# Pacing of the final combine and normalisation steps against the last shared-expert groups in the tail of the timetable

A Trainium2 kernel in raw Bass, reviewed for correctness before it was run.

## The reference

~~~python
import numpy as np
import jax
import jax.numpy as jnp
def _softmax(x, axis=-1):
    return jax.nn.softmax(x, axis=axis)
def _gelu(x):
    return jax.nn.gelu(x, approximate=True)
def _silu(x):
    return jax.nn.silu(x)
def _sigmoid(x):
    return jax.nn.sigmoid(x)
def _layernorm(x, axis=-1, eps=1e-05):
    m = jnp.mean(x, axis=axis, keepdims=True)
    v = jnp.var(x, axis=axis, keepdims=True)
    return (x - m) / jnp.sqrt(v + eps)
def _scatter_add(tgt, idx, src, axis=0):
    return tgt.at[idx].add(src)
def _segment_sum(src, seg, n):
    return jax.ops.segment_sum(src, seg, n)
kernel_name = 'mk_sandwich_d1_jaxref_r4_d6cbc8'
def setup_inputs(seed: int=0):
    np.random.seed(seed)
    _w = jnp.asarray
    def _L0_attn_setup():
        import jax, jax.numpy as jnp
        import numpy as np
        B, T, D, N, R = (2, 512, 256, 16, 64)
        key = jax.random.key(seed)
        ks = jax.random.split(key, 8)
        sc = 0.02
        return {'x': jax.random.normal(ks[0], (B, T, D), jnp.float32), 'W_in': jax.random.normal(ks[1], (2 * D, D), jnp.float32) * sc, 'conv_w': jax.random.normal(ks[2], (D, 3), jnp.float32) * sc, 'W_x': jax.random.normal(ks[3], (R + 2 * N, D), jnp.float32) * sc, 'W_dt': jax.random.normal(ks[4], (D, R), jnp.float32) * sc, 'b_dt': jnp.ones((D,), jnp.float32), 'A_log': jnp.full((D, N), -2.0, jnp.float32), 'D_param': jnp.ones((D,), jnp.float32), 'W_C': jax.random.normal(ks[5], (D, N), jnp.float32) * sc, 'W_out': jax.random.normal(ks[6], (D, D), jnp.float32) * sc}
    _L0_attn_in = _L0_attn_setup()
    def _L0_ffn_setup():
        import jax, jax.numpy as jnp
        import numpy as np
        TOP_K = 2
        key = jax.random.key(seed)
        ks = jax.random.split(key, 6)
        B, S, H, F, E = (4, 512, 256, 1024, 8)
        x = jax.random.normal(ks[0], (B, S, H), dtype=jnp.float32)
        gate_w = jax.random.normal(ks[1], (E, H), dtype=jnp.float32) * 0.02
        W1 = jax.random.normal(ks[2], (E, H, F), dtype=jnp.float32) * (1.0 / np.sqrt(H))
        b1 = jnp.zeros((E, F), dtype=jnp.float32)
        W2 = jax.random.normal(ks[3], (E, F, H), dtype=jnp.float32) * (1.0 / np.sqrt(F))
        b2 = jnp.zeros((E, H), dtype=jnp.float32)
        sW1 = jax.random.normal(ks[4], (H, F), dtype=jnp.float32) * (1.0 / np.sqrt(H))
        sb1 = jnp.zeros((F,), dtype=jnp.float32)
        sW2 = jax.random.normal(ks[5], (F, H), dtype=jnp.float32) * (1.0 / np.sqrt(F))
        sb2 = jnp.zeros((H,), dtype=jnp.float32)
        return {'x': x, 'gate_w': gate_w, 'W1': W1, 'b1': b1, 'W2': W2, 'b2': b2, 'sW1': sW1, 'sb1': sb1, 'sW2': sW2, 'sb2': sb2}
    _L0_ffn_in = _L0_ffn_setup()
    _d = {'L0_attn_x': _L0_attn_in['x'], 'L0_attn_W_in': _L0_attn_in['W_in'], 'L0_attn_conv_w': _L0_attn_in['conv_w'], 'L0_attn_W_x': _L0_attn_in['W_x'], 'L0_attn_W_dt': _L0_attn_in['W_dt'], 'L0_attn_b_dt': _L0_attn_in['b_dt'], 'L0_attn_A_log': _L0_attn_in['A_log'], 'L0_attn_D_param': _L0_attn_in['D_param'], 'L0_attn_W_C': _L0_attn_in['W_C'], 'L0_attn_W_out': _L0_attn_in['W_out'], 'L0_ffn_gate_w': _L0_ffn_in['gate_w'], 'L0_ffn_W1': _L0_ffn_in['W1'], 'L0_ffn_b1': _L0_ffn_in['b1'], 'L0_ffn_W2': _L0_ffn_in['W2'], 'L0_ffn_b2': _L0_ffn_in['b2'], 'L0_ffn_sW1': _L0_ffn_in['sW1'], 'L0_ffn_sb1': _L0_ffn_in['sb1'], 'L0_ffn_sW2': _L0_ffn_in['sW2'], 'L0_ffn_sb2': _L0_ffn_in['sb2']}
    _x0 = _d['L0_attn_x']
    _d['L0_attn_x'] = jax.random.normal(jax.random.fold_in(jax.random.key(seed), 1), (4, 1024, 256), dtype=_x0.dtype)
    del _x0
    return _d
def reference(L0_attn_x, L0_attn_W_in, L0_attn_conv_w, L0_attn_W_x, L0_attn_W_dt, L0_attn_b_dt, L0_attn_A_log, L0_attn_D_param, L0_attn_W_C, L0_attn_W_out, L0_ffn_gate_w, L0_ffn_W1, L0_ffn_b1, L0_ffn_W2, L0_ffn_b2, L0_ffn_sW1, L0_ffn_sb1, L0_ffn_sW2, L0_ffn_sb2):
    def _L0_attn_ref(x, W_in, conv_w, W_x, W_dt, b_dt, A_log, D_param, W_C, W_out):
        import jax, jax.numpy as jnp
        import numpy as np
        B, T, D, N, R = (2, 512, 256, 16, 64)
        xz = jnp.einsum('btd,ed->bte', x, W_in)
        xc, z = jnp.split(xz, 2, axis=-1)
        xp = jnp.pad(xc, ((0, 0), (1, 1), (0, 0)))
        xconv = xp[:, :-2] * conv_w[:, 0] + xp[:, 1:-1] * conv_w[:, 1] + xp[:, 2:] * conv_w[:, 2]
        xs = jax.nn.silu(xconv)
        x_dbl = jnp.einsum('btd,ed->bte', xs, W_x)
        dt_param = x_dbl[..., :R]
        Bp = x_dbl[..., R:R + N]
        Cp = x_dbl[..., R + N:]
        dt = jax.nn.softplus(dt_param @ W_dt.T + b_dt) + 1e-05
        A_disc = jnp.exp(-jnp.exp(A_log)[None, None] * dt[..., None])
        Bx = Bp[:, :, None, :] * dt[..., None] * xs[..., None]
        C = Cp @ W_C.T
        def step(s, inp):
            A_t, Bx_t = inp
            s = A_t * s + Bx_t
            return (s, s.sum(-1))
        s0 = jnp.zeros((x.shape[0], D, N), x.dtype)
        _, ssum = jax.lax.scan(step, s0, (A_disc.transpose(1, 0, 2, 3), Bx.transpose(1, 0, 2, 3)))
        ssum = ssum.transpose(1, 0, 2)
        y = C * ssum + D_param * xs
        return jnp.einsum('btd,ed->bte', y, W_out) * jax.nn.silu(z)
    def _L0_ffn_ref(x, gate_w, W1, b1, W2, b2, sW1, sb1, sW2, sb2):
        import jax, jax.numpy as jnp
        import numpy as np
        TOP_K = 2
        B, S, H = x.shape
        E = gate_w.shape[0]
        x_flat = x.reshape(-1, H)
        logits = x_flat @ gate_w.T
        probs = jax.nn.softmax(logits.astype(jnp.float32), axis=-1)
        top_w, sel = jax.lax.top_k(probs, TOP_K)
        top_w = top_w / jnp.sum(top_w, axis=-1, keepdims=True)
        combine = jnp.sum(jax.nn.one_hot(sel, E, dtype=top_w.dtype) * top_w[..., None], axis=1)
        combine = combine.astype(x.dtype)
        h = jax.nn.gelu(jnp.einsum('th,ehf->tef', x_flat, W1) + b1[None], approximate=False)
        y = jnp.einsum('tef,efh->teh', h, W2) + b2[None]
        out = jnp.einsum('teh,te->th', y, combine)
        sh = jax.nn.gelu(x_flat @ sW1 + sb1, approximate=False)
        out = out + sh @ sW2 + sb2
        return out.reshape(B, S, H)
    x = L0_attn_x
    x = x + _layernorm(_L0_attn_ref(_layernorm(x, axis=-1), L0_attn_W_in, L0_attn_conv_w, L0_attn_W_x, L0_attn_W_dt, L0_attn_b_dt, L0_attn_A_log, L0_attn_D_param, L0_attn_W_C, L0_attn_W_out), axis=-1)
    x = x + _layernorm(_L0_ffn_ref(_layernorm(x, axis=-1), L0_ffn_gate_w, L0_ffn_W1, L0_ffn_b1, L0_ffn_W2, L0_ffn_b2, L0_ffn_sW1, L0_ffn_sb1, L0_ffn_sW2, L0_ffn_sb2), axis=-1)
    return x
_drawn_inputs = setup_inputs
def setup_inputs(seed=0):
    import zlib
    import numpy as np
    out = dict(_drawn_inputs(seed))
    spreads = {'L0_attn_b_dt': (1.0, 0.6),
     'L0_attn_A_log': (-2.0, 0.6),
     'L0_attn_D_param': (1.0, 0.2),
     'L0_ffn_b1': (0.0, 0.1),
     'L0_ffn_b2': (0.0, 0.1),
     'L0_ffn_sb1': (0.0, 0.1),
     'L0_ffn_sb2': (0.0, 0.1)}
    factors = {'L0_attn_W_x': 50.436, 'L0_attn_W_dt': 64.0, 'L0_attn_W_C': 47.309}
    for name, (base, spread) in spreads.items():
        noise = np.random.default_rng([zlib.crc32(name.encode()), seed]).standard_normal(out[name].shape)
        drawn = base * np.exp(spread * noise) if base else spread * noise
        out[name] = jnp.asarray(drawn.astype(out[name].dtype))
    for name, factor in factors.items():
        out[name] = (out[name] * factor).astype(out[name].dtype)
    return out
~~~

## The kernel before

This version passed the check below.

Parts that the change does not touch are left out, as marked.

~~~python
import itertools
from contextlib import ExitStack
import concourse.bass as bass
from concourse import mybir
T, D, F, E, NB, TB = 4096, 256, 1024, 8, 4, 1024
NC, TC = 8, 512
NTOK = T // 128
NR = NC // 2
TILES = [-(-(4 * TC * (r + 1) - E * 255) // 256) for r in range(NR)]
NT = TILES[-1]
NHALF = (2 * T - 256 * NT + E * 127) // 128
NHALF += NHALF % 2
NDUO = NHALF // 2
NUNIT = NT + NHALF
LROWS = E * (T // 128) + NHALF
MOST = max(NHALF, *(b - a for a, b in zip([0] + TILES, TILES)))
CI, CT, CO, CM8, CBASE, CFIRST, CIOTA, CMH, CEP = 0, 128, 256, 384, 392, 400, 408, 432, 440
CW = 441
AHEAD = 8
NA, NS = 9, 7
NY = 3
FIRST_POST, LAST_POST, FIRST_PREP, LAST_PREP = 0, 29, 0, 25
LATE = 5
NGEN, NALL = 5, 8
SBUF_END = 229376
def routed_order():
    order = [("t", m) for m in range(TILES[-2])]
    tiles, duos = [("t", m) for m in range(TILES[-2], NT)], [("d", m) for m in range(NDUO)]
    while tiles or duos:
        order += tiles[:1] + duos[:1]
        tiles, duos = tiles[1:], duos[1:]
    return order
ROUTED = routed_order()
def round_of(group):
    kind, m = group
    return NR - 1 if kind == "d" else next(r for r in range(NR) if m < TILES[r])
def units(group):
    kind, m = group
    return [m] if kind == "t" else [NT + 2 * m, NT + 2 * m + 1]
def columns(group):
    kind, m = group
    first = 2 * m if kind == "t" else 2 * NT + 2 * m
    return [first, first + 1]
def timetable():
    rows, groups, agenda = [], [], []
    use, posted, open_uses = itertools.count(), set(), set()
    now, room_for, listed = [0], [NGEN], [0]
    def say(*row):
# ... lines 49 to 81 left out
    def prep(i):
# ... lines 83 to 95 left out
        say("conv", i, 1)
        say("z_out", i, 0, z0)
        yield
        say("z_out", i, 1, z1)
        yield
        say("silu", i)
        yield
        yield
        d, p, t0, t1 = (next(use) for _ in range(4))
        say("dtc", i, d)
        yield
        say("bp", i, p)
        say("dtc_out", i, d)
        yield
        say("bp_out", i, p)
        yield
        say("dt", i, 0, t0)
        say("mid", i)
        yield
        say("dt", i, 1, t1)
        say("dt_out", i, 0, t0)
        say("mid_out", i)
        yield
        say("low", i)
        say("dt_out", i, 1, t1)
        yield
        say("softplus", i, t0, t1)
        say("low_out", i)
        yield
        if i + 1 < NC:
            say("load_x", i + 1)
        say("dt_sum", i, 0, t0)
        say("dt_sum", i, 1, t1)
        say("u", i)
        yield
    decayed = [0]
    def decay_until(m):
        while decayed[0] < min(m, 32 * NC):
            say("decay", *divmod(decayed[0], 32))
            decayed[0] += 1
    def main(i):
        if i == 0:
            say("spread", 0, 0)
        for k in range(32):
            m = 32 * i + k
            decay_until(m + AHEAD + 1 if k > LAST_PREP else min(m + AHEAD + 1, 32 * i + 32))
            if k % 2 == 0 and m + 2 < 32 * NC:
                say("spread", *divmod(m // 2 + 1, 16))
            if k % 2 == 0:
                say("mult", i, k // 2)
            say("scan", i, k)
            yield
    def post(i):
        late = i == NC - 1
        c0, c1, w0, w1 = (next(use) for _ in range(4))
        say("load_xr", i)
        say("cmat", i, 0, c0)
        yield
        say("cmat", i, 1, c1)
        say("ymul", i, 0, c0)
        yield
        say("ymul", i, 1, c1)
        say("yadd", i, 0, c0)
        yield
        say("yadd", i, 1, c1)
        yield
        say("wout", i, 0, w0)
        yield
        say("wout", i, 1, w1)
        yield
        say("gated", i, 0, w0)
        yield
        say("gated", i, 1, w1)
        yield from normalised(2, i, late)
        say("residual", i, late)
        yield
        if not late:
            yield
            yield
            yield
        say("store_x1", i, late)
        yield from normalised(3, i, late)
        later(1, "store_xn", i)
        yield from crossed("nT", i)
        yield
        g = next(use)
        say("logit", i, g)
        yield
        say("lg_out", i, g)
        posted.add(i)
        if i < LATE:
            waiting_s.extend([("s", i, 0), ("s", i, 1)])
        yield
    def route(r):
        while 2 * r + 1 not in posted:
            yield
        yield
        say("top2", r)
        yield
        say("soft", r)
        g = next(use)
        say("count", r, g)
        yield
        yield
        say("weigh", r)
        say("place", r, g)
        yield
        for n in range(16):
            say("table", r, n)
            if n == 2:
                say("select", r)
            elif n == 5 and r == NR - 1:
                say("select", NR)
            if r < NR - 1 or n % 2:
                yield
        yield
        for m in range(TILES[r - 1] if r else 0, TILES[r]):
            say("ids", m)
        if r == NR - 1:
            for m in range(NHALF):
                say("ids", NT + m)
        for _ in range(4):
            yield
        listed[0] = TILES[r] if r < NR - 1 else len(ROUTED)
    waiting_s = []
    late_s = [("s", i, q) for i in range(LATE, NC) for q in range(2)]
    taken = [0]
    turned, upped, downed = [0], set(), set()
    fetched = {"gather": 0, "w1": 0, "w2": 0}
    order = [u for group in ROUTED for u in units(group)]
    slots = {"w1": [0, 1], "w2": [0, 1]}
    holder = {"w1": {}, "w2": {}}
    ready_at = {}
    def fetch():
        n = fetched["gather"]
        if n < min(listed[0], turned[0] + 2):
            say("gather", n)
            ready_at["rows", n] = now[0] + 4
            fetched["gather"] += 1
        most = sum(len(units(group)) for group in ROUTED[:listed[0]])
        for w, done in (("w1", upped), ("w2", downed)):
            n = fetched[w]
            if n < most:
                slot = slots[w][0]
                before = holder[w].get(slot)
                if before is None or before in done:
                    say("fetch", w, order[n], slot, before)
                    slots[w].append(slots[w].pop(0))
                    holder[w][slot] = order[n]
                    ready_at[w, order[n]] = now[0] + 5
                    fetched[w] += 1
    def ready(n):
        return (n < listed[0] and all(now[0] >= ready_at.get(key, 1 << 30)
                                      for key in [("rows", n), ("w1", units(ROUTED[n])[0])]))
    def take(group):
        groups.append(group)
        return len(groups) - 1
    def up(n, direct):
        held = None
        for u in range(4):
            yield from room(2)
            g = next(use)
            say("up", n, u, g)
            if held:
                say("up_out", *held)
            held = (n, u, g, direct)
            if groups[n][0] == "d" and u == 1:
                upped.add(units(groups[n])[0])
            yield
        say("up_out", *held)
        if groups[n][0] != "s":
            upped.add(units(groups[n])[-1])
    def down(n, direct):
        yield from room(2)
        g = next(use)
        for p in range(4):
            say("down", n, p, g)
            yield
        if direct:
            say("down_out", n, g)
        else:
            later(3, "down_out", n, g)
        if groups[n][0] != "s":
            downed.update(units(groups[n]))
            later(2 if direct else 5, "scatter", n)
        elif groups[n][1] < LATE:
            later(2 if direct else 5, "store", n)
    def turn(s):
        yield from room(2)
        g = next(use)
        say("turn", s, g)
        yield
        if room_for[0] == NGEN:
            yield
        say("turn_out", s, g)
        turned[0] += 1
    def pairs():
        while True:
            two = []
            for _ in range(2):
                tile = ready(taken[0]) and ROUTED[taken[0]][0] == "t"
                if tile and (not waiting_s or two):
                    two.append(take(ROUTED[taken[0]]))
                    taken[0] += 1
                    yield from turn(taken[0] - 1)
                    yield
                elif waiting_s:
                    two.append(take(waiting_s.pop(0)))
                else:
                    break
                yield from up(two[-1], False)
            if not two:
                if ended[0]:
                    return
                yield
                continue
            for n in two:
                say("gelu", n, n == two[-1])
            for _ in range(3):
                yield
            for n in two:
                yield from down(n, False)
            if ended[0]:
                return
    ended = [False]
    def direct():
        def pick():
            if waiting_s:
                group = waiting_s.pop(0)
            elif ready(taken[0]):
                group = ROUTED[taken[0]]
                taken[0] += 1
            elif taken[0] == len(ROUTED) and late_s:
                group = late_s.pop(0)
            else:
                return None
            if group[0] != "s":
                yield from turn(taken[0] - 1)
            return take(group)
        behind, n = None, None
        while True:
            if n is None:
                n = yield from pick()
            if n is None:
                if behind is not None:
                    yield from down(behind, True)
                    behind = None
                elif not late_s:
                    return
                else:
                    yield
                continue
            yield from up(n, True)
            following = yield from pick()
            if behind is not None:
                yield from down(behind, True)
            behind, n = n, following
    def part(side, n):
        for _ in range(n):
            next(side, None)
    def length(gen):
        n = sum(1 for _ in gen)
        rows.clear()
        posted.clear()
        open_uses.clear()
        waiting_s.clear()
        agenda.clear()
        return n
    n_prep, n_post = length(prep(1)), length(post(1))
    use = itertools.count()
    beside = pairs()
    routing = (step for r in range(NR) for step in route(r))
    for _ in prep(0):
        pass
    for i in range(NC):
        ahead = prep(i + 1) if i + 1 < NC else iter(())
        behind = post(i - 1) if i else iter(())
        done_post = done_prep = 0
        for k, _ in enumerate(main(i)):
            tick()
            if k >= FIRST_POST:
                want = min(n_post, -(-n_post * (k + 1 - FIRST_POST) // (LAST_POST + 1 - FIRST_POST)))
                part(behind, want - done_post)
                done_post = max(want, done_post)
            if k >= FIRST_PREP:
                want = min(n_prep, -(-n_prep * (k + 1 - FIRST_PREP) // (LAST_PREP + 1 - FIRST_PREP)))
                part(ahead, want - done_prep)
                done_prep = max(want, done_prep)
            part(routing, 1)
            if i:
                part(beside, 1)
        part(behind, 99)
        part(ahead, 99)
    last = post(NC - 1)
    ended[0] = True
    for _ in beside:
        tick()
        part(last, 1)
    say("widen")
    room_for[0] = NALL
    beside = direct()
    for n, _ in enumerate(last):
        tick()
        part(beside, 1 + n % 2)
    for w in slots:
        slots[w][:0] = [2, 3]
    loaded = 0
    while listed[0] < len(ROUTED):
        next(routing, None)
        tick()
        part(beside, 1 + now[0] % 2)
    for n, _ in enumerate(beside):
        tick()
        if n % 8 == 4 and loaded < NC:
            say("load_s", loaded)
            loaded += 1
        if len(downed) == NUNIT:
            break
    while agenda:
        tick()
    say("load_z")
    final = finishing(say)
    n_final = 3 + 2 * NC
    done = 0
    left = sum(8 for group in late_s) + 8
    for n, _ in enumerate(beside):
        tick()
        want = min(n_final - 4, n_final * max(0, n - 3) // left)
        part(final, want - done)
        done = max(done, want)
    for _ in final:
        pass
    return rows, groups
def finishing(say):
    for i in range(LATE, NC):
        say("premix", i)
        yield
    for i in range(NC):
        if i < LATE:
            say("mix", i)
        say("stats", 4, i)
        yield
        if i:
            say("normal", 4, i - 1, False)
        say("scales", 4, i)
        if i:
            say("result", i - 1)
        yield
    say("normal", 4, NC - 1, True)
    say("result", NC - 1)
TAKING = {"xT", "nT", "xc", "z", "dtc", "bp", "dt", "cmat", "wout", "logit", "count", "turn", "up", "down"}
GIVING = {"xT_out", "nT_out", "xc_out", "z_out", "dtc_out", "bp_out", "dt_sum", "yadd", "gated", "lg_out",
          "place", "turn_out", "up_out", "down_out"}
TOP, WEIGH, PLACE = 13, 3, 7
SELECTED = [19 * (r + 1) for r in range(NR)] + [19 * NR + 16]
def used(step, a):
    return a[2] if step == "up_out" else a[-1]
def emptied(step, a):
    i, n = (*a, 0, 0)[:2]
    if step in ("xT", "nT", "z"):
        return step + "_out", 2 * i + n + 1
    if step == "xc":
        return "xc_out", 6 * i + 3 * n + 3
    if step == "dtc":
        return "dtc_out", i + 1
    if step == "bp":
        return "bp_out", 2 * i + 2
    if step == "dt":
        return "dt_done", 2 * i + n + 1
    if step == "cmat":
        return "yadd", 2 * i + n + 1
    if step == "wout":
        return "gated", 2 * i + n + 1
    if step == "logit":
        return "lg_out", i + 1
    if step == "count":
        return "place", PLACE * (i + 1)
    if step == "turn":
        return "turn_out", i + 1
    if step == "up":
        return "up_out", 4 * i + n + 1
    if step == "down" and n == 3:
        return "down_out", i + 1
def banks():
    where, turns, before, held, last, at, size = {}, {}, {}, set(), {}, -1, NGEN
    for step, *a in PLAN:
        if step == "widen":
            size = NALL
        elif step in TAKING and a[-1] not in where:
            g = a[-1]
            assert len(held) < size
            at = (at + 1) % size
            while at in held:
                at = (at + 1) % size
            held.add(at)
            if at in last:
                before[g], turns[g] = EMPTIED[last[at]], turns[last[at]] + 1
            else:
                before[g], turns[g] = ("scan", 32 * NC) if at >= NGEN else None, 1
            where[g], last[at] = at, g
        elif step in GIVING:
            held.discard(where[used(step, a)])
    return where, turns, before
PLAN, GROUPS = timetable()
EMPTIED = {row[-1]: e for row in PLAN if (e := emptied(row[0], row[1:]))}
BANK, TURN, BEFORE = banks()
NTH = {group: n for n, group in enumerate(GROUPS)}
DOWN = {row[1]: row[3] for row in PLAN if row[0] == "down"}
TURNED = {row[1]: row[2] for row in PLAN if row[0] == "turn"}
APART = sum(row[0] == "gelu" for row in PLAN)
assert all(row[1] < APART for row in PLAN if row[0] == "gelu")
SLOT = {(row[1], row[2]): row[3] for row in PLAN if row[0] == "fetch"}
FILLED = {}
for (w, unit), slot in SLOT.items():
    FILLED[w, unit] = 1 + sum(k[0] == w and SLOT[k] == slot for k in FILLED)
GROUP_OF = {unit: n for n, group in enumerate(GROUPS) if group[0] != "s" for unit in units(group)}
UNIT_ROUND = {unit: round_of(group) for group in ROUTED for unit in units(group)}
def stored():
    value, slot = {}, {(routed, k): 0 for routed in (False, True) for k in range(NY)}
    for n, group in enumerate(GROUPS):
        routed = group[0] != "s"
        slot[routed, n % NY] += 32 if routed else 16 if group[1] < LATE else 0
        value[n] = slot[routed, n % NY]
    return value, [slot[True, k] for k in range(NY)]
STORED, ALL_STORED = stored()
def act_tiles(split):
    return (0, 2) if split else range(4)
def build(nc, x, W_inT, conv_w, W_xT, W_dtT, b_dt, A_log, D_param, W_CT, W_outT, gate_wT,
          W1, b1, W2, b2, sW1, sb1, sW2, sb2, cst, sel, vals, out):
    f32, bf16, i32, u32 = mybir.dt.float32, mybir.dt.bfloat16, mybir.dt.int32, mybir.dt.uint32
    ALU, ACT, AX = mybir.AluOpType, mybir.ActivationFunctionType, mybir.AxisListType
    x1_d = nc.dram_tensor("x1_d", [T, D], f32, kind="Internal").ap()
    xn_d = nc.dram_tensor("xn_d", [T, D], f32, kind="Internal").ap()
    sh_d = nc.dram_tensor("sh_d", [T, D], f32, kind="Internal").ap()
    z_d = nc.dram_tensor("z_d", [2 * T, D], f32, kind="Internal").ap()
    list_d = nc.dram_tensor("list_d", [LROWS * 128, 2], i32, kind="Internal").ap()
    lists = list_d.rearrange("(r p) w -> p r w", p=128)
    with ExitStack() as ctx:
        at = [nc.sbuf_base + -nc.sbuf_base % 32]
        def put(name, shape, dt=f32):
            n = 2 if dt == bf16 else 4
            for s in shape[1:]:
                n *= s
            a = nc.alloc_sbuf_tensor_at(name, shape, dt, offset=at[0]).ap()
            at[0] += n + -n % 32
            return a
        def sem(name):
            return ctx.enter_context(nc.semaphore(name))
        def rows8(a):
            return a.rearrange("(j p) d -> p j d", p=128)
        C = put("C", [128, CW])
        SEL = put("SEL", [96, 16], bf16)
        ident, tri, ones = C[:, CI:CI + 128], C[:, CT:CT + 128], C[:, CO:CO + 128]
        iom8, iota = C[:, CM8:CM8 + 8], C[:, CIOTA:CIOTA + MOST]
        filled, begun = C[:, CBASE:CBASE + 8], C[:, CFIRST:CFIRST + 8]
        mhalf, eps = C[:, CMH:CMH + 8], C[:, CEP:CEP + 1]
        VAL = put("VAL", [128, 64, 2], i32)
        wxz = put("wxz", [128, 2, 512])
        wx = put("wx", [128, 2, 176])
        wdc = put("wdc", [80, 256])
        wout = put("wout", [128, 2, 256])
        wg = put("wg", [128, 2, 8])
        cw = put("cw", [128, 2, 3])
        bdt = put("bdt", [128, 2])
        nea = put("nea", [128, 2, 16])
        Dp = put("Dp", [128, 2])
        s1 = put("s1", [128, 2, F])
        s2 = put("s2", [128, 8, D])
        sb1t = put("sb1t", [128, 8])
        sb2t = put("sb2t", [128, D])
        lg = put("lg", [128, NTOK, 8])
        wts = put("wts", [128, 2, NTOK])
        texp = put("texp", [128, NUNIT], i32)
        trow = put("trow", [128, NUNIT], i32)
        posi = put("posi", [128, 64], i32)
        ID = put("ID", [128, 2 * NT + NHALF, 2], i32)
        R = put("R", [128, 4 * 64])
        pr, oh1, oh2, eq = (R[:, 64 * i:64 * i + 64].rearrange("p (j e) -> p j e", e=8) for i in range(4))
        pos, ge = pr, R[:, 64:64 + 8 * MOST].rearrange("p (k e) -> p k e", e=8)
        M = put("M", [128, 9, 8])
        mx, m2, ix, dd = (put(f"q{i}", [128, 8]) for i in range(4))
        posf = put("posf", [128, 16])
        fi = put("fi", [128, 8], i32)
        ff_, av, te, ts, vv, dv, xx = (put(f"e{i}", [128, 8]) for i in range(7))
        ef, ad = put("ef", [128, MOST]), put("ad", [128, MOST])
        stats = {k: put(f"stats{k}", [128, 4, 6]) for k in (1, 2, 3, 4)}
        mv = {k: put(f"mv{k}", [128, 4, 2]) for k in (1, 2, 3, 4)}
        rs = {k: [put(f"rs{k}{i}", [128, 4]) for i in range(2)] for k in (1, 2, 3, 4)}
        nm = {k: [put(f"nm{k}{i}", [128, 4]) for i in range(2)] for k in (1, 2, 3, 4)}
        edge = put("edge", [128, 2, 8])
        carry = put("carry", [128, 32])
        nT = [put(f"nT{i}", [128, 2, 512]) for i in range(3)]
        hT = [put(f"hT{i}", [128, 8, 256]) for i in range(2)]
        y = [put(f"y{i}", [128, 2, 256]) for i in range(NY)]
        rows = at[0]
        PADS = put("PADS", [128, LROWS, 2], i32)
        at[0] = rows
        G = [put(f"G{i}", [128, 2, 256]) for i in range(2)]
        XT = [put(f"XT{i}", [128, 2, 256]) for i in range(2)]
        bb1 = [put(f"bb1{i}", [128, 8]) for i in range(2)]
        bb2 = [put(f"bb2{i}", [128, D]) for i in range(2)]
        weights = at[0]
        w1 = [put(f"w1{i}", [128, 2, F]) for i in range(2)]
        w2 = [put(f"w2{i}", [128, 8, D]) for i in range(2)]
        kept = at[0]
        Xr = [put(f"Xr{i}", [128, 2, 256]) for i in range(2)]
        xnb = put("xnb", [128, 4, 256])
        bp32 = xnb[0:96, 0:2, :].rearrange("p j d -> p (j d)")
        xnT = put("xnT", [128, 2, 512])
        xs = [put(f"xs{i}", [128, 2, 512]) for i in range(2)]
# ... lines 606 to 610 left out
        A = [put(f"A{i}", [128, 512]) for i in range(NA)]
        S0 = [[put(f"Ssum{i}{c}", [128, 512]) for c in range(2)] for i in range(2)]
        S = [put(f"S{i}", [128, 512]) for i in range(NS)]
# ... lines 614 to 626 left out
        SS = [put(f"SS{n}", [128, 2, 256]) for n in range(2 * LATE)]
        assert at[0] <= SBUF_END
        at[0] = weights
        Z = [[put(f"Z{n}{k}", [128, 2, 256]) for k in range(2)] for n in range(16)]
        assert at[0] <= more
        PSUM = ctx.enter_context(nc.psum_tensor("psum", [128, 8 * 512], f32))
        PS = [PSUM[:, 512 * i:512 * i + 512] for i in range(8)]
        BB, UB = PS[0:2], PS[2]
# ... lines 635 to 666 left out
        st_y, st_sh = ([sem(f"stored_{k}{i}") for i in range(NY)] for k in "ys")
        got_l = [sem(f"got_l{i}") for i in range(NC)]
        got_z = [sem(f"got_z{i}") for i in range(16)]
        premix, mix, resd = sem("premix"), sem("mix"), sem("result")
# ... lines 671 to 678 left out
        def act_normals(kind, i):
            return 4 * (i + 1) - (2 if i >= (0 if kind == 1 else NC - 1) else 0)
        def wait_stored(eng, n):
            if n >= 0:
# ... lines 683 to 687 left out
        def _(eng):
# ... lines 689 to 693 left out
            for step, *a in PLAN:
# ... lines 695 to 785 left out
                elif step == "nT":
                    i, c, g = a
                    ps = take(g)
                    if c == 0:
                        eng.wait_ge(norma[3], act_normals(3, i))
                        if i == NC - 1:
                            eng.wait_ge(normv[3], 2)
                    for j in range(4):
# ... lines 794 to 804 left out
                elif step == "count":
                    r, g = a
                    ps = take(g)
                    eng.wait_ge(top, TOP * (r + 1) + 1)
                    eng.matmul(ps[:, 0:72], tri, M.rearrange("p j e -> p (j e)"), start=True, stop=False)
                    for j in range(8):
                        t = eng.matmul(ps[:, 8 * j + 8:72], ones, M[:, j:j + 1, :].to_broadcast([128, 8 - j, 8]),
                                       start=False, stop=j == 7)
                    t.then_inc(full[BANK[g]], 1)
                elif step == "turn":
# ... lines 815 to 859 left out
                elif step == "down":
                    n, part, g = a
                    kind, *what = GROUPS[n]
                    k = part // 2
                    if part == 0:
                        take(g)
                        if n < APART:
# ... lines 867 to 870 left out
                    if kind != "s":
                        unit = units(GROUPS[n])[k if kind == "d" else 0]
                        w = w2[SLOT["w2", unit]]
                        if part == 0 or kind == "d" and part == 2:
                            wait_weights(eng, "w2", unit)
                    for f in range(4 * (part % 2), 4 * (part % 2) + 4):
                        t = eng.matmul(bank(g)[:, 256 * k:256 * k + 256], hT[n % 2][:, f, 128 * k:128 * k + 128],
                                       w[:, f, :], start=f == 0, stop=f == 7)
                    if part == 3:
                        t.then_inc(full[BANK[g]], 1)
        @block.vector
        def _(eng):
# ... lines 883 to 896 left out
            def apply(kind, i):
                eng.wait_ge(nmd[kind], i + 1)
                for j in (1, 3):
                    eng.tensor_scalar(into(kind, i, j), of(kind, i, j), rs[kind][i % 2][:, j:j + 1],
                                      nm[kind][i % 2][:, j:j + 1], ALU.mult, ALU.add).then_inc(normv[kind], 1)
            done = {}
            def one(s, i):
                i.then_inc(s, 1)
                done[s] = done.get(s, 0) + 1
                eng.wait_ge(s, done[s])
            def over_e(v):
                return v.unsqueeze(2).to_broadcast([128, 8, 8])
            def over_j(v, n=8):
                return v.unsqueeze(1).to_broadcast([128, n, 8])
            def best(score, m, oh):
                one(top, eng.reduce_max(m, score, axis=AX.X))
                one(top, eng.tensor_tensor(eq, score, over_e(m), ALU.is_equal))
                one(top, eng.tensor_tensor(eq, eq, over_j(iom8), ALU.mult))
                one(top, eng.tensor_reduce(ix, eq, axis=AX.X, op=ALU.min))
                one(top, eng.tensor_tensor(oh, over_e(ix), over_j(iom8), ALU.is_equal))
            eng.wait_ge(got_c, 48)
            for step, *a in PLAN:
                if step == "stats":
# ... lines 920 to 929 left out
                    for j in range(n):
# ... lines 931 to 934 left out
                        elif kind == 3 and j % 2 == 0:
                            if b == NC - 1:
                                eng.wait_ge(x1v, j // 2 + 1)
                            else:
                                eng.wait_ge(x1p, 2 * b + j // 2 + 1)
                        elif kind == 4 and j % 2 == 0:
                            if b < LATE:
                                eng.wait_ge(mix, 2 * (2 * b + j // 2) + 2)
                            else:
# ... lines 944 to 955 left out
                elif step == "normal":
                    kind, b, both = a
                    if kind == 1 and b == 0:
# ... lines 959 to 962 left out
                        eng.tensor_scalar(hx[0:8, :], hx[0:8, :], rs[4][0][0:8, 0:1], nm[4][0][0:8, 0:1],
                                          ALU.mult, ALU.add).then_inc(edge_n, 1)
                    if kind != 4 or both:
                        if kind != 4:
                            scales(kind, b)
# ... lines 968 to 1043 left out
                elif step == "top2":
# ... lines 1045 to 1055 left out
                    one(top, eng.tensor_tensor(dd, m2, mx, ALU.subtract))
                    assert done[top] == TOP * (r + 1) + 1
                elif step == "weigh":
                    r, = a
# ... lines 1060 to 1063 left out
                    one(weigh, eng.tensor_tensor(wts[:, 1, sl], dd, wts[:, 0, sl], ALU.mult))
                    assert done[weigh] == WEIGH * (r + 1)
                elif step == "place":
                    r, g = a
# ... lines 1068 to 1075 left out
                    one(place, eng.tensor_tensor(filled, filled, bank(g)[:, 64:72], ALU.add))
                    assert done[place] == PLACE * (r + 1)
                elif step == "select":
                    r, = a
# ... lines 1080 to 1097 left out
                    one(select, eng.reduce_sum(ef[:, 0:q], ge[:, 0:q, :], axis=AX.X))
                    one(select, eng.tensor_scalar(texp[:, sl], ef[:, 0:q], 7.0, None, ALU.min))
                    one(select, eng.tensor_tensor(ge[:, 0:q, :], ge[:, 0:q, :], over_j(dv, q), ALU.mult))
                    one(select, eng.reduce_sum(ad[:, 0:q], ge[:, 0:q, :], axis=AX.X))
                    one(select, eng.scalar_tensor_tensor(ad[:, 0:q], ad[:, 0:q], vv[:, 0:1], iota[:, 0:q], ALU.add, ALU.add))
                    one(select, eng.tensor_scalar(trow[:, sl], ad[:, 0:q], 1.0 if rest else 2.0, None, ALU.mult))
                    if not rest:
                        one(select, eng.tensor_scalar(xx, ts, -1.0, float(q), ALU.mult, ALU.add))
                        one(select, eng.scalar_tensor_tensor(xx, xx, 0.0, av, ALU.max, ALU.min))
                        one(select, eng.tensor_tensor(begun, begun, xx, ALU.add))
                    assert done[select] == SELECTED[r]
                elif step == "turn_out":
                    n, g = a
# ... lines 1111 to 1114 left out
                elif step == "down_out":
# ... lines 1116 to 1118 left out
                    if n == 0:
                        eng.wait_ge(got_s, 64)
                    if kind == "s" and what[0] >= LATE:
                        i, q = what
                        eng.wait_ge(premix, 4 * (i - LATE) + 2 * q + 2)
                        to = Z[2 * i + q][0]
                        eng.tensor_tensor(to.rearrange("p j d -> p (j d)"), to.rearrange("p j d -> p (j d)"), bank(g),
# ... lines 1126 to 1136 left out
                elif step == "premix":
                    i, = a
                    eng.wait_ge(weigh, WEIGH * NR)
                    for n in (2 * i, 2 * i + 1):
                        eng.wait_ge(got_z[n], 32)
                        for k in range(2):
# ... lines 1143 to 1146 left out
                            t.then_inc(premix, 1)
                            eng.wait_ge(premix, 4 * (i - LATE) + 2 * (n - 2 * i) + k + 1)
                elif step == "mix":
                    i, = a
# ... lines 1151 to 1162 left out
                elif step == "result":
                    i, = a
                    for q in range(2):
                        n = 2 * i + q
                        if i == NC - 1:
                            eng.wait_ge(norma[4], act_normals(4, i - 1) + q + 1)
                            eng.wait_ge(normv[4], q + 1)
                        else:
                            eng.wait_ge(norma[4], 4 * i + 2 * q + 2)
                        eng.wait_ge(got_l[i], 64 if i < LATE else 32)
                        eng.tensor_tensor(X1[n], X1[n], Z[n][0], ALU.add).then_inc(resd, 1)
        @block.scalar
# ... lines 1175 to 1331 left out
        def _(eng):
# ... lines 1333 to 1336 left out
            for step, *a in PLAN:
# ... lines 1338 to 1420 left out
                elif step == "scatter":
                    n, = a
                    eng.wait_ge(down_out, n + 1)
                    for k, col in enumerate(columns(GROUPS[n])):
                        eng.indirect_dma_start(
                            z_d, bass.IndirectOffsetOnAxis(ap=ID[:, col, 1:2].bitcast(u32), axis=0),
                            y[n % NY][:, k, :], None, bounds_check=2 * T - 1, oob_is_err=False,
                        ).then_inc(st_y[n % NY], 16)
        @block.sync
        def _(eng):
# ... lines 1431 to 1462 left out
            for step, *a in PLAN:
# ... lines 1464 to 1479 left out
                elif step == "store_xn":
                    i, = a
                    eng.wait_ge(norma[3], act_normals(3, i))
                    if i == NC - 1:
                        eng.wait_ge(normv[3], 2)
                    eng.dma_start(rows8(xn_d[TC * i:TC * (i + 1), :]), nb).then_inc(st_xn, 16)
# ... lines 1486 to 1501 left out
                elif step == "fetch":
# ... lines 1503 to 1509 left out
                    elif slot >= 2:
                        eng.wait_ge(lg_out, NC)
                        eng.wait_ge(st_x1, 16 * NC)
                        eng.wait_ge(st_xn, 16 * NC)
                    eng.wait_ge(select, SELECTED[NR if unit >= NT else UNIT_ROUND[unit]])
                    e = eng.value_load(texp[0:1, unit:unit + 1], min_val=0, max_val=E - 1)
# ... lines 1516 to 1521 left out
                elif step == "load_s":
                    i, = a
                    if i == 0:
                        eng.wait_ge(lg_out, NC)
                        eng.wait_ge(st_x1, 16 * NC)
                        eng.wait_ge(st_xn, 16 * NC)
                    for q in range(2):
                        n = 2 * i + q
                        if i < LATE:
                            wait_stored(eng, NTH["s", i, q])
                            eng.dma_start(SS[n], rows8(sh_d[256 * n:256 * n + 256, :])).then_inc(got_l[i], 16)
                        eng.dma_start(X1[n], rows8(x1_d[256 * n:256 * n + 256, :])).then_inc(got_l[i], 16)
                elif step == "load_z":
                    for k in range(NY):
                        eng.wait_ge(st_y[k], ALL_STORED[k])
                    for n in [*range(2 * LATE, 16), *range(2 * LATE)]:
                        for k in range(2):
                            r0 = T * k + 256 * n
# ... lines 1540 to 1548 left out
def kernel(**inputs):
# ... lines 1550 to 1587 left out
    }
    nc = bacc.Bacc("TRN2", target_bir_lowering=False, num_devices=1)
    aps = {n: nc.dram_tensor(n, v.shape, mb.dt.from_np(v.dtype), kind="ExternalInput").ap()
           for n, v in arrays.items()}
    out = nc.dram_tensor("out", (NB, TB, D), mb.dt.float32, kind="ExternalOutput").ap()
# ... lines 1593 to 1596 left out
~~~

## The change

The tail of the plan interleaves `finishing` (premix, mix, final layernorm, residual) with the last shared-expert groups that `direct()` still has to run. The old pacing spread the steps proportionally over an estimated length and held the last four back. The new pacing emits one finishing step on every second trip. A late chunk's statistics are released as soon as its second half is recorded in `summed`, so more of the last layernorm overlaps the remaining matmuls and less is left for the end.

~~~diff
--- before.py
+++ after.py
@@ -272,8 +272,9 @@
             say("down", n, p, g)
             yield
         if direct:
             say("down_out", n, g)
+            summed.add(groups[n])
         else:
             later(3, "down_out", n, g)
         if groups[n][0] != "s":
             downed.update(units(groups[n]))
@@ -316,9 +317,9 @@
             for n in two:
                 yield from down(n, False)
             if ended[0]:
                 return
-    ended = [False]
+    ended, summed = [False], set()
     def direct():
         def pick():
             if waiting_s:
                 group = waiting_s.pop(0)
@@ -414,16 +415,15 @@
     while agenda:
         tick()
     say("load_z")
     final = finishing(say)
-    n_final = 3 + 2 * NC
     done = 0
-    left = sum(8 for group in late_s) + 8
     for n, _ in enumerate(beside):
         tick()
-        want = min(n_final - 4, n_final * max(0, n - 3) // left)
-        part(final, want - done)
-        done = max(done, want)
+        chunk, whole = divmod(done - (NC - LATE), 2)
+        if n >= 6 and n % 2 and (whole or chunk < LATE or ("s", chunk, 1) in summed):
+            part(final, 1)
+            done += 1
     for _ in final:
         pass
     return rows, groups
 def finishing(say):
~~~

## The check

The check is the build for the chip, then a run in the instruction-level simulator with its race detector on. The run must end, and the outputs must be finite and agree with the reference within bounds. The ways it can end:

A. it passes
B. a data race: two accesses to the same memory (SBUF, PSUM or DRAM) that nothing orders, a PSUM bank conflict among them
C. a semaphore race: a wait that different increments can meet, or an increment or clear that is not ordered with a wait and can change what the wait sees
D. deadlock or hang: instructions wait on each other for ever, whether the build finds the cycle, the simulator stops, or the run times out
E. NaN or inf turns up in an output or on the way
F. wrong values: finite, but they differ from the reference by more than the check allows
G. a read of memory that was never written or still holds another tile's data, or an access out of bounds
H. the build refuses the kernel: no space, an operand or instruction that the hardware rules do not allow, or a check of the builder such as low-precision accumulation
I. the chip stops the program with an error

## The review, before the run

The change only alters the order of rows in `PLAN`. Each engine executes its rows in that order, so the risk is a row that waits on a later row of the same engine.

**Riskiest: `premix` against the first late `down_out`, both on the vector engine.**
- For a group `("s", i, q)` with `i >= LATE`, `down_out` runs `eng.wait_ge(premix, 4 * (i - LATE) + 2 * q + 2)`. Group `("s", 5, 0)` needs premix >= 2.
- The visible increments are `t.then_inc(premix, 1)` in the vector block's own `premix` branch. It makes two per n over two n, so four per chunk, which matches the wait formula with no other contributor.
- Row `("premix", 5)` must therefore precede the `down_out` row of `("s", 5, 0)`.

**State at the break.**
- After `up` of the last routed group, `pick()` returns s(5,0). After `up` of s(5,0) it returns s(5,1). Then `down` of the last routed group runs.
- Its completion fills `downed`. The same resume enters `up` of s(5,1), says u=0 and yields. The loop breaks there on `len(downed) == NUNIT`.
- `room(2)` should add no yields. Eight banks are available after `widen`, and `direct()` alone holds one or two. The old `left`, eight per group still in `late_s` plus eight, agrees with four yields per `up` and four per `down`.

**Trips of the last loop.** Each trip resumes `beside` first and runs the body afterwards.
- n=0, 1, 2: `up` u=1, 2, 3 of s(5,1).
- n=3, 4, 5, 6: `down` p=0, 1, 2, 3 of s(5,0).
- n=7: the resume says `down_out` of s(5,0), then `up` u=0 of s(6,0). Only then does the body run.

**Old pacing.** Two late groups were already popped, so `left` was 4·8+8 = 40 and `n_final` was 19. At n=6, 19·3//40 = 1, so premix 5 was said in the body of n=6. That is one trip before its consumer, with no slack.

**New pacing.** `n >= 6 and n % 2` rejects n=6 because it is even. The first `part(final, 1)` is at n=7, after that trip's `down_out`. The rows become `down_out` s(5,0), `up` s(6,0), `premix` 5. The vector engine waits for premix >= 2 while its own increments stand behind the wait. This never resolves, and the final statistics and results behind it never run.

**Later rows, checked and ordered correctly.**
- `premix` 6 falls at n=9 and 7 at n=11. Their first consumers are `down_out` at n=23 and n=39.
- `divmod(done - (NC - LATE), 2)` with done = 0, 1, 2 gives (-2,1), (-1,0), (-1,1), so all three premix steps are released. done = 3 gives chunk 0.
- Chunks 0 to 4 do not depend on late groups. Their stats fall at n=13, 17, 21, 25, 29.
- Stats 5 is due at n=33 and s(5,1) is summed at n=15. Stats 6 is due at n=37 and s(6,1) is summed at n=31.
- Stats 7 waits for s(7,1), which is summed only when `beside` ends. It is emitted by the drain `for _ in final`, after that `down_out`.
- `summed` holds group tuples such as `("s", 5, 1)`, and `take` appends the same tuples. Groups go down in order, so q=1 implies q=0.

**Memory, banks and numerics.**
- `finishing` takes no PSUM bank, and the take and give rows of `direct()` keep their order, so `BANK`, `TURN` and `BEFORE` should be unchanged.
- The internal order of `finishing` is unchanged, so cumulative counts for stats, scales, normal and result still match. No buffer, shape or arithmetic changes.

The place that deserves the least trust is the condition `n >= 6 and n % 2`, which moves the first premix one trip too late. The remaining doubt is the hidden body of `room`: a single extra yield before n=7 would restore the order.

Chances: A 9%, B 2%, C 1%, D 85%, E 0.5%, F 1%, G 0.5%, H 0.5%, I 0.5%.
Forecast: D.

## The result

The version deadlocked.

~~~text
DeadlockException: Deadlock detected!
simulate(): machine quiescent with 58 timeline(s) still parked — deadlock:
  core 0 I-11044: parked on SemWait { wait: SyncWait { sync_type: semaphore, id: 127, ant_name: Some("stats4_done"), wait_mode: sem_ge_imm, wait_value: Some(3), wait_reg: None }, receive_overhead_ns: 35 }
  core 0 I-11046: parked on DeviceAcquire { device: Engine { engine: Pool, component: WAIT_STAGE }, role: OTHER, parts: DeviceParts { mask: 65535, mode: 0 } }
  core 0 I-11048: parked on DeviceAcquire { device: Engine { engine: Pool, component: WAIT_STAGE }, role: OTHER, parts: DeviceParts { mask: 65535, mode: 0 } }
  core 0 I-11050: parked on DeviceAcquire { device: Engine { engine: Pool, component: WAIT_STAGE }, role: OTHER, parts: DeviceParts { mask: 65535, mode: 0 } }
  core 0 I-11052: parked on DeviceAcquire { device: Engine { engine: Pool, component: WAIT_STAGE }, role: OTHER, parts: DeviceParts { mask: 65535, mode: 0 } }
  core 0 I-11054: parked on DeviceAcquire { device: Engine { engine: Pool, component: WAIT_STAGE }, role: OTHER, parts: DeviceParts { mask: 65535, mode: 0 } }
  core 0 I-11056: parked on DeviceAcquire { device: Engine { engine: Pool, component: WAIT_STAGE }, role: OTHER, parts: DeviceParts { mask: 65535, mode: 0 } }
  core 0 I-11058: parked on DeviceAcquire { device: Engine { engine: Pool, component: WAIT_STAGE }, role: OTHER, parts: DeviceParts { mask: 65535, mode: 0 } }
  core 0 I-13957: parked on SemWait { wait: SyncWait { sync_type: semaphore, id: 240, ant_name: Some("result"), wait_mode: sem_ge_imm, wait_value: Some(1), wait_reg: None }, receive_overhead_ns: 0 }
  core 0 I-13995: parked on DeviceAcquire { device: Engine { engine: Pool, component: WAIT_STAGE }, role: OTHER, parts: DeviceParts { mask: 65535, mode: 0 } }
  core 0 I-3556: parked on DeviceAcquire { device: Engine { engine: PE, component: WAIT_STAGE }, role: OTHER, parts: DeviceParts { mask: 65535, mode: 0 } }
  core 0 I-3556: parked on SemWait { wait: SyncWait { sync_type: semaphore, id: 180, ant_name: Some("down_out"), wait_mode: sem_ge_imm, wait_value: Some(47), wait_reg: None }, receive_overhead_ns: 29 }
  core 0 I-3557: parked on DeviceAcquire { device: Engine { engine: PE, component: WAIT_STAGE }, role: OTHER, parts: DeviceParts { mask: 65535, mode: 0 } }
  core 0 I-3558: parked on DeviceAcquire { device: Engine { engine: PE, component: WAIT_STAGE }, role: OTHER, parts: DeviceParts { mask: 65535, mode: 0 } }
  core 0 I-3559: parked on DeviceAcquire { device: Engine { engine: PE, component: WAIT_STAGE }, role: OTHER, parts: DeviceParts { mask: 65535, mode: 0 } }
[cut]
~~~

## The repair

A later version passed the same check. Against the failing version:

~~~diff
--- before.py
+++ after.py
@@ -414,19 +414,19 @@
             break
     while agenda:
         tick()
     say("load_z")
     final = finishing(say)
     done = 0
     for n, _ in enumerate(beside):
         tick()
         chunk, whole = divmod(done - (NC - LATE), 2)
-        if n >= 6 and n % 2 and (whole or chunk < LATE or ("s", chunk, 1) in summed):
+        if n % 2 and (whole or chunk < LATE or ("s", chunk, 1) in summed):
             part(final, 1)
             done += 1
     for _ in final:
         pass
     return rows, groups
 def finishing(say):
     for i in range(LATE, NC):
         say("premix", i)
         yield
~~~

## Why

**The fault.** The line `if n >= 6 and n % 2 and (whole or chunk < LATE or ("s", chunk, 1) in summed):` first holds at n = 7. Row `("premix", 5)` is therefore planned one trip too late. Waiter and holder both belong to the vector engine, which executes its rows of `PLAN` in order.

**Code order.** When the last loop starts, `direct()` has already said the first `up` of s(5,1). Trips n = 0, 1, 2 say the other three `up` rows. Trips n = 3 to 6 say the four `down` parts of s(5,0). Trip n = 7 resumes `beside` before the loop body runs, so it says `down_out` of s(5,0) and `up` of s(6,0). Only then does the body say `premix` 5.

**Who waits for whom.** The earlier row, `down_out` of s(5,0), executes `eng.wait_ge(premix, 4 * (i - LATE) + 2 * q + 2)`, which needs premix to reach 2. The later row, `premix` 5, makes the increments with `t.then_inc(premix, 1)`. The vector engine stops at the earlier row and never reaches the later one.

The old formula gave 19·2//40 = 0 at n = 5 and 19·3//40 = 1 at n = 6. It planned `premix` 5 one trip before the consumer.

**The tool's message.** `TILES` works out to 1, 9, 17 and 25, so NT is 25. NHALF is 22 and NDUO is 11, giving 36 routed groups. Ten shared groups have `i < LATE`. `pick` takes late groups only when `waiting_s` is empty and `taken[0] == len(ROUTED)`, so s(5,0) is group 46. Its completion is `down_out` 47, since readers wait for `n + 1`. The message shows PE parked on `down_out` with wait value 47, which is exactly the output that cannot be produced.

The wait on `result` for 1 and the wait on `stats4_done` for 3 fit too. The finishing `stats` and `result` rows all lie behind the blocked one.

**The repair.** Removing `n >= 6` is the whole change. `premix` 5 is then said in the body of n = 1, 6 at n = 3 and 7 at n = 5. The consumers are `down_out` of s(5,0) at n = 7, s(6,0) at n = 23 and s(7,0) at n = 39. Each producer now precedes its consumer on the same engine, so the cycle is gone. This is a cure, and the later version passed the same check.

The three premix steps have `done` 0, 1 and 2, hence negative chunks, so the `summed` test does not delay them. The `summed` set, the parity test and the deletion of `n_final` and `left` are unchanged by the repair. The parity test shares in the fault, since with `n >= 6` it moves the first step from n = 6 to n = 7; without `n >= 6` it does no harm here. The later statistics still come in a legal order. For example, stats 6 falls at n = 31, where s(6,1) is summed earlier in the same trip.

**Not settled.** The printed part of the message shows no wait on `premix`, which is where the vector engine would stand, and it does not name the engine that waits on `stats4_done`. The increments of `stats4_done` are left out, so the meaning of its value 3 is not shown. Which line of PE's code makes the wait for 47 is not shown either. The body of `room` is left out. The trip count assumes it adds no yields there, and the deadlock and the repair agree with that.

## On a chip

The fault would hang a chip as well, though no chip run is shown. The Trainium skill's PSUM page says VectorE's queue is strict FIFO, so an instruction waiting for an increment that a later instruction of the same engine makes can never proceed. Its page on debugging hangs lists unsatisfiable semaphore waits as a cause of kernel hangs.

## The review in hindsight

The review found the fault and chose the right letter. The deciding step was to count generator trips and to note that "Each trip resumes `beside` first and runs the body afterwards". That put `down_out` of s(5,0) ahead of `premix` 5 inside trip n = 7.

Working the old formula through with `left` = 40 helped as well. It showed that the earlier version had only one trip of margin, so `n >= 6` together with the parity test was enough to lose it.

The review left the hidden `room` as its main doubt, which was fair because its body is not printed. It did not number the groups. Counting 36 routed and ten early shared groups would have predicted the value 47 that the tool reported.

## What to carry to other kernels

When a change re-paces rows in a planned schedule, list each row that waits on a semaphore raised by another row of the same engine, and check that the producer is still said first. Count trips with real numbers, including whether a generator is resumed before or after the loop body, because a shift of one trip was enough here. A readiness guard on later steps does not protect earlier producer steps, which also need a latest allowed trip.
